# A change to a kernel

A Trainium2 kernel in raw Bass. Each change is traced through the code before it is run; then its result is given, and at the end why.

## The inputs

The reference program's inputs, by name, type and shape:

~~~text
L0_attn_hidden_states: float32 [8, 256, 256]
L0_attn_Wi: float32 [256, 256]
L0_attn_Wf: float32 [256, 256]
L0_attn_Wg: float32 [256, 256]
L0_attn_g_norm_weight: float32 [256]
L0_attn_Wo: float32 [256, 256]
L0_ffn_gate_w: float32 [8, 256]
L0_ffn_router_bias: float32 [8]
L0_ffn_W1: float32 [8, 256, 176]
L0_ffn_W3: float32 [8, 256, 176]
L0_ffn_W2: float32 [8, 176, 256]
L0_ffn_sw1: float32 [352, 256]
L0_ffn_sw3: float32 [352, 256]
L0_ffn_sw2: float32 [256, 352]
L1_attn_Wq: float32 [256, 256]
L1_attn_bq: float32 [256]
L1_attn_Wk: float32 [256, 256]
L1_attn_bk: float32 [256]
L1_attn_Wv: float32 [256, 256]
L1_attn_bv: float32 [256]
L1_attn_Wo: float32 [256, 256]
L1_attn_bo: float32 [256]
L1_ffn_gate_w: float32 [256, 16]
L1_ffn_expert_bias: float32 [16]
L1_ffn_shared_gate_w: float32 [256, 128]
L1_ffn_shared_up_w: float32 [256, 128]
L1_ffn_shared_down_w: float32 [128, 256]
L1_ffn_experts_gate_up: float32 [16, 256, 256]
L1_ffn_experts_down: float32 [16, 128, 256]
~~~

## The kernel

This version passes the check below. Parts that the changes do not touch are left out, as marked.

~~~python
import numpy as np
import concourse.bass as bass
from concourse import mybir
from contextlib import ExitStack
F32 = mybir.dt.float32
F16 = mybir.dt.float16
I32 = mybir.dt.int32
ALU = mybir.AluOpType
ACT = mybir.ActivationFunctionType
AX = mybir.AxisListType
P = 128
D = 256
# ... lines 13 to 18 left out
NTT = T // P
GT = 4
NG = NTT // GT
# ... lines 22 to 41 left out
def macaron_kernel(nc, a, out):
    ctx = ExitStack()
    with ctx:
# ... lines 45 to 48 left out
        X = sb("X", [P, NTT, D])
        XT = sb("XT", [P, KD, T])
        XN = sb("XN", [P, NTT, D])
        Y2 = sb("Y2", [P, NTT, D])
# ... lines 53 to 92 left out
        wts = sb("wts", [P, 2, NTT])
# ... lines 94 to 160 left out
        marked = Y2[:, :, :].rearrange("p t d -> p (t d)").bitcast(F16)
# ... lines 162 to 201 left out
        for n in ("f0", "h", "f1", "a"):
# ... lines 203 to 212 left out
            elif n == "h":
# ... lines 214 to 244 left out
        def stage(number, kind, prev):
            nd = BY_DVE[kind]
            copies = NTT if kind == "h" else 2 * NG
            totals = dict(stats=NTT, aggr=NG, stdev=NG, rstd=NG, xn_dve=NG * nd, xn_act=NG * (GT - nd),
                          xT_psum=copies, xT=copies)
# ... lines 250 to 253 left out
            if mixes:
                m = LAYERS[kind]["m"]
                nk, tiles = len(m.KS), m.TILES
                totals |= dict(combined1=NTT, slotted=NG, rows_out=16 * 2 * NTT, rl_psum=NG, rl_copied=NG, lg_psum=NG, scored=NG,
                               route=ROUTE_STEPS, both=NG, carried=NG, pos_psum=NG, listed=1, list_psum=1, experts=1, starts=1, closed=1,
                               up=NG * nk, silu=NG * nk, hid=NG * nk, down=NTT, shared_added=NTT)
                if prev is None:
# ... lines 261 to 263 left out
                                              "r_hT", "r_down", "r_y")}
                lists = dict(row_in=[16 * turns(tiles, q) for q in range(R)], y_out=[16 * turns(tiles, q) for q in range(R)],
                             y_in=[32] * (2 * NG))
            elif kind == "h":
                totals |= {k: KD * NG for k in ("f_psum", "i_psum", "g_psum", "keep", "in_", "si", "sq", "t1",
                                                "t2", "scan", "gw", "so", "t3", "t")}
                totals |= dict(ms_psum=NG, ms=NG // 2, rms=NG // 2, o_psum=NTT)
            else:
                totals |= dict(q_psum=B, q=B * KD, k_psum=B, k=B * KD, v_psum=B, v=B, s_psum=B * KD,
                               f_psum=B * KD, fT=B * KD, o_psum=B, bo=NG, exp=B * 2 * HEADS, pm=B * 2 * HEADS)
                totals |= {k: B * HEADS for k in ("mx", "nm", "ri", "pT_psum")}
                totals |= dict(pT0=B * KD, pT1=B * KD)
            got = {k: count(k, n) for k, n in totals.items()}
            got |= {k: [count(f"{k}{q}", n) for q, n in enumerate(each)] for k, each in lists.items()}
            got |= dict(kind=kind, prev=prev, mixes=mixes, nd=nd, x_new=count(f"x_new{number % 2}", NTT))
            return got
        stages, prev = [], None
        kinds = ["f0", "h", "f0", "f1", "a", "f1"]
        for number, kind in enumerate(kinds):
            prev = stage(number, kind, prev)
            stages.append(prev)
        for s, follows in zip(stages, stages[1:] + [None]):
            s["next"] = follows
        EARLY = 2
        def early(s):
            return s["prev"] is not None and s["prev"]["kind"] == "a"
        def logits_bank(s, g):
# ... lines 291 to 296 stand in the diff
        out_stored = sem("out_stored")
        def normalised(eng, s, g, t):
            nd = s["nd"]
            if t < nd:
                eng.wait_ge(*s["xn_dve"](nd * g + t + 1))
            else:
                eng.wait_ge(*s["xn_act"]((GT - nd) * g + t - nd + 1))
        MAP_STEP = 5
        map_bank = bank[4 + (MAP_STEP - 1) % 2]
        HELD = {"f0": 2, "f1": 0}
        HELD_UP = {len(MOE0.KS): 11, len(MOE1.KS): NG}
        def down_bank(s, g, half):
            held = g - HELD[s["kind"]]
            return bank[(6, 7)[half] if held < 0 or held % 2 == 0 else (2, 4)[half]]
        def known(j):
            return isinstance(j, int)
        def after(j, n):
            return not known(j) or j >= n
        def rounds(eng, tiles, body, more=0, ahead=None):
            ahead = ahead or (lambda j, n: None)
            turned = (tiles - 2 * R) // R
            rest = 2 * R - 2 + turned * R
            ahead(0, 2 * R - 2)
            for j in range(2 * R - 2):
                body(j, j % R, j // R)
            with eng.Fori(1, turned + 1) as i:
                ahead(R * i + R - 2, R)
# ... lines 324 to 335 left out
        def _(sp):
            x_dram = a["x"].rearrange("(g t p) d -> g p t d", g=NG, p=P)
            def load_x(g):
                sp.dma_start(X[:, g * GT:(g + 1) * GT, :], x_dram[g]).then_inc(x_in[g], 16)
# ... lines 340 to 352 left out
            for n, s in enumerate(stages):
# ... lines 354 to 358 left out
                if s["prev"] is None:
# ... lines 360 to 371 left out
                def load_rows(j, q, r):
                    row = held["rows"][j - held["first"] if known(j) else (q - held["first"]) % R]
                    if known(j) and j == 0:
                        if s["prev"] is None:
# ... lines 376 to 386 left out
                for u in range(2 * NG):
                    sp.dma_start(XN[:, 2 * u:2 * u + 2, :], first[u]).then_inc(s["y_in"][u].sem, 16)
                    sp.dma_start(Y2[:, 2 * u:2 * u + 2, :], second[u]).then_inc(s["y_in"][u].sem, 16)
                if s["prev"] is None:
# ... lines 391 to 397 left out
            for u in range(2 * NG):
                sp.wait_ge(*last["x_new"](2 * (u + 1)))
                sp.dma_start(out_t[u], X[:, 2 * u:2 * u + 2, :]).then_inc(out_stored, 16)
            sp.wait_ge(out_stored, 16 * 2 * NG)
        @block.gpsimd
        def _(pool):
# ... lines 404 to 410 left out
            def in_turn(s, g, t):
                if early(s) and g == 0:
                    pool.wait_ge(*s["prev"]["s_psum"](12 + t))
                elif s["kind"] == "f0":
                    if g in (1, 2) and t == 0:
                        pool.wait_ge(*s["lg_psum"](g + 2))
                    elif g == 3 and t == 0:
                        pool.wait_ge(*s["up"](9))
                    elif g == 3 and t == 2:
                        pool.wait_ge(*s["down"](GT))
                elif t == 2:
                    if g in (1, 2) and not (early(s) and g == 2):
                        pool.wait_ge(*s["lg_psum"](g + 2))
                    elif g == 3:
                        pool.wait_ge(*s["up"](1))
            for n, s in enumerate(stages):
                if not s["mixes"]:
                    continue
                tiles = LAYERS[s["kind"]]["m"].TILES
                for g in range(NG):
                    pool.wait_ge(*s["slotted"](g + 1))
                    if n == 2 and g == 0:
                        pool.wait_ge(regions_zero, 16 * MAXE)
                    for i in range(GT * g, GT * (g + 1)):
                        in_turn(s, g, i - GT * g)
                        for k in range(2):
                            scatter(x_rows, slots[:, k, i:i + 1], XN[:, i, :], s["rows_out"])
                pool.wait_ge(*s["rows"](1))
                for j in range(tiles):
                    pool.wait_ge(*s["r_y"](j + 1))
                    scatter(y_rows[s["kind"]], f_rows[:, j:j + 1], ys[j % R], s["y_out"][j % R])
                follows = stages[n + 1] if n + 1 < len(stages) else None
                if follows and follows["kind"] == "a":
                    pool.wait_ge(*follows["xn_act"](NTT))
                    for g in range(NG):
                        span = slice(GT * g, GT * (g + 1))
                        pool.tensor_tensor(X[:, span, :], X[:, span, :], abo[:, :].unsqueeze(1).broadcast_to((P, GT, D)),
                                           ALU.add).then_inc(follows["bo"].sem, 1)
        @block.scalar
        def _(act):
            act.wait_ge(eps_set, 1)
            act.activation(unused[:, :], epsc[:, :], ACT.Sqrt)
            def stdev(s, g):
                act.wait_ge(*s["aggr"](g + 1))
                act.activation(sd[:, bass.ds(g * GT, GT)], mv[:, bass.ds(g * GT, GT), 1], ACT.Sqrt,
                               bias=epsc[:, :]).then_inc(s["stdev"].sem, 1)
            def normalise(s, g):
                act.wait_ge(*s["shift"](g + 1))
                for i in range(GT * g + s["nd"], GT * (g + 1)):
                    act.activation(XN[:, i, :], X[:, i, :], ACT.Identity, scale=rs[:, i:i + 1],
                                   bias=shift[:, i:i + 1]).then_inc(s["xn_act"].sem, 1)
            def copy_pair(s, g, h, b):
                act.wait_ge(*s["xT_psum"](2 * g + h + 1))
                at = (GT * g + 2 * h) * P
                act.activation(XT[:, :, at:at + 2 * P], bank[b][:, :].rearrange("p (k n) -> p k n", k=KD),
                               ACT.Copy).then_inc(s["xT"].sem, 1)
            def copy_pairs(s, g, banks):
                copy_pair(s, g, 0, banks[0])
                copy_pair(s, g, 1, banks[1])
            def copy_xT(s, g, t, banks=2):
                act.wait_ge(*s["xT_psum"](GT * g + t + 1))
                act.activation(XT[:, :, bass.ds((GT * g + t) * P, P)],
                               bank[t % banks][:, 0:D].rearrange("p (k n) -> p k n", k=KD),
                               ACT.Copy).then_inc(s["xT"].sem, 1)
            def logits(s, g):
                act.wait_ge(*s["rl_psum"](g + 1))
# ... lines 477 to 483 left out
            def mixture(s):
# ... lines 485 to 493 left out
                if not early(s):
                    stdev(s, 0)
                    normalise(s, 0)
                for g in range(EARLY if early(s) else 0, NG):
                    if not (early(s) and g == EARLY):
                        copy_pairs(s, g, (0, 1))
# ... lines 500 to 502 left out
                    if g == 0 and nk > 1:
                        stdev(s, g + 1)
# ... lines 505 to 507 left out
                    if g + 1 < NG and not (g == 0 and nk > 1):
                        stdev(s, g + 1)
                    if nk > 1 or early(s):
                        score(s, g)
                    if g + 1 < NG:
                        normalise(s, g + 1)
# ... lines 514 to 516 left out
                def xT(j, q, r):
# ... lines 518 to 532 left out
                def step(j, q, r):
                    if not known(j) or j < m.TILES:
                        silu(j, q, r)
                    if not known(j) or j + 2 < m.TILES:
                        xT(j + 2, (q + 2) % R, None)
                    if after(j, 2):
                        y(j - 2, (q - 2) % R, r if q >= 2 else r - 1)
                xT(0, 0, 0)
                xT(1, 1, 0)
# ... lines 542 to 544 left out
            def recurrence(s):
# ... lines 546 to 582 left out
                stdev(s, 0)
                for t in range(GT):
                    copy_xT(s, 0, t, banks=2)
                stdev(s, 1)
                for g in range(NG):
                    first(g)
                    if g + 2 < NG:
                        stdev(s, g + 2)
# ... lines 591 to 594 left out
            def attention(s):
                follows = s["next"]
                def queries(b, side):
                    act.wait_ge(*s["q_psum"](b + 1))
                    for c in range(KD):
                        act.activation(qT[:, side, c, :], bank[1][:, c * S:(c + 1) * S], ACT.Identity,
                                       bias=abq[:, c:c + 1]).then_inc(s["q"].sem, 1)
                def keys(b, side):
                    act.wait_ge(*s["k_psum"](b + 1))
                    for c in range(KD):
                        act.activation(kT[:, side, c, :], bank[1][:, c * S:(c + 1) * S], ACT.Identity,
                                       bias=abk[:, c:c + 1]).then_inc(s["k"].sem, 1)
                def exps(b, c):
                    for h in range(2):
                        n = HEADS * b + 2 * c + h
                        act.wait_ge(*s["nm"](n + 1))
                        if after(b, 1) or c:
                            act.wait_ge(*s["pT_psum"](n - 1))
                        for q in range(BT):
                            act.activation(pm[h][:, q, :], bank[2 + h][:, q * S:(q + 1) * S], ACT.Exp,
                                           scale=SCORE_SCALE, bias=nm[h][:, q:q + 1],
                                           accum_out=sm[h][:, q:q + 1]).then_inc(s["exp"].sem, 1)
                def copy_pT(b, c):
                    act.wait_ge(*s["pT_psum"](HEADS * b + 2 * c + 1))
                    if after(b, 1) or c:
                        act.wait_ge(*s["f_psum"](KD * b + c))
                    act.activation(pT[0], bank[4][:, :].rearrange("p (k n) -> p k n", k=2),
                                   ACT.Copy).then_inc(s["pT0"].sem, 1)
                def features(b, c, side):
                    act.wait_ge(*s["f_psum"](KD * b + c + 1))
                    act.activation(fT[:, side, c, :], bank[6][:, c * S:(c + 1) * S], ACT.Copy).then_inc(s["fT"].sem, 1)
                def step(b, side):
                    for c in range(KD):
                        pb, pc = before(b, c)
                        back = (b or c) and pb < B
                        g, at = ripe(b, c)
                        if back:
                            copy_pT(pb, pc)
                        if at == 3 and 0 <= g < EARLY:
# ... lines 634 to 641 stand in the diff
                            keys(b + 1, 1 - side)
                        if at == 2 and 0 <= g <= EARLY:
# ... lines 644 to 651 stand in the diff
                            normalise(follows, g)
                        if at == 2 and 0 <= g <= EARLY:
                            copy_pair(follows, g, 1, 1)
                        if at == 3 and 0 <= g < EARLY:
                            score(follows, g)
# ... lines 657 to 669 stand in the diff
                if s["mixes"]:
                    mixture(s)
                elif s["kind"] == "h":
                    recurrence(s)
                else:
                    attention(s)
        @block.tensor
        def _(pe):
            loaded(pe, "const")
            def transpose_x(s, g, t, banks=2):
                i = GT * g + t
                normalised(pe, s, g, t)
                if i >= banks:
                    pe.wait_ge(*s["xT"](i - banks + 1))
                for k in range(KD):
                    last = pe.transpose(bank[t % banks][:, k * P:(k + 1) * P], XN[:, i, k * P:(k + 1) * P], ident[:, :])
                last.then_inc(s["xT_psum"].sem, 1)
            def transpose_pair(s, g, h, b):
                for t in (2 * h, 2 * h + 1):
                    normalised(pe, s, g, t)
                    for k in range(KD):
                        at = k * 2 * P + t % 2 * P
                        last = pe.transpose(bank[b][:, at:at + P], XN[:, GT * g + t, k * P:(k + 1) * P], ident[:, :])
                last.then_inc(s["xT_psum"].sem, 1)
            def transpose_pairs(s, g, banks):
                for h in range(2):
                    if g:
                        pe.wait_ge(*s["xT"](2 * (g - 1) + h + 1))
                    transpose_pair(s, g, h, banks[h])
            def logits(s, g):
                L = LAYERS[s["kind"]]
                pe.wait_ge(*s["xT"](2 * (g + 1)))
# ... lines 702 to 710 left out
            def logits_back(s, g):
                pe.wait_ge(*s["rl_copied"](g + 1))
                if early(s) and g == EARLY:
                    pe.wait_ge(*s["prev"]["x_new"](NTT))
# ... lines 715 to 729 left out
            def mixture(s):
# ... lines 731 to 743 left out
                def shared_down(g):
                    pe.wait_ge(*s["hid"](nk * (g + 1)))
                    for h in range(2):
                        if g >= HELD[s["kind"]] + 2:
                            pe.wait_ge(*s["shared_added"](GT * (g - 2) + 2 * (h + 1)))
                        elif 0 < g < HELD[s["kind"]]:
# ... lines 750 to 770 left out
                for g in range(EARLY if early(s) else 0, NG):
                    if not (early(s) and g == EARLY):
# ... lines 773 to 780 left out
                    if g == 0:
# ... lines 782 to 784 left out
                        if s["prev"] is not None and s["prev"]["mixes"]:
                            pe.wait_ge(*s["prev"]["shared_added"](NTT))
# ... lines 787 to 810 left out
                def xT(j, q, r):
# ... lines 812 to 853 left out
                def step(j):
# ... lines 855 to 861 left out
                    if j + 2 < m.TILES:
                        xT(j + 2, (q + 2) % R, (j + 2) // R)
# ... lines 864 to 870 left out
                xT(0, 0, 0)
                xT(1, 1, 0)
# ... lines 873 to 879 left out
            def recurrence(s):
# ... lines 881 to 884 left out
                def project(g):
                    pe.wait_ge(*s["xT"](GT * (g + 1)))
# ... lines 887 to 910 left out
                def project_out(g):
                    pe.wait_ge(*s["t"](KD * (g + 1)))
                    for t in range(GT):
                        i = GT * g + t
                        if i >= 2:
                            pe.wait_ge(*s["x_new"](i - 1))
# ... lines 917 to 921 left out
                pe.wait_ge(*s["prev"]["shared_added"](NTT))
# ... lines 923 to 929 left out
            def attention(s):
                follows = s["next"]
# ... lines 932 to 938 left out
                def queries(b):
                    pe.wait_ge(*s["xT"](b + 1))
                    if after(b, 1):
                        pe.wait_ge(*s["k"](KD * b))
                    project(b, "wq", s["q_psum"])
                def keys(b):
                    pe.wait_ge(*s["q"](KD * (b + 1)))
                    g, at = ripe(b - 1, 1)
                    if at == 3 and 0 <= g < EARLY:
                        pe.wait_ge(*follows["xT"](2 * (g + 1)))
                    project(b, "wk", s["k_psum"])
                def values(b, side):
                    pe.wait_ge(*s["xT"](b + 1))
                    if after(b, 1):
                        pe.wait_ge(*s["v"](b))
                    if after(b, 3):
                        pe.wait_ge(*s["x_new"](BT * (b - 2)))
# ... lines 956 to 960 left out
                def scores(b, c, side):
                    if c == 0:
                        pe.wait_ge(*s["k"](KD * (b + 1)))
                    if b == 0 and c == 0:
                        pe.wait_ge(*s["prev"]["shared_added"](NTT))
# ... lines 966 to 991 left out
                    for k in range(BT):
                        for h in range(2):
                            at = (2 * c + h) * HD
                            last = pe.matmul(bank[6][h * HD:(h + 1) * HD, c * S:(c + 1) * S], vv[:, side, k, at:at + HD],
                                             pT[h][:, k, :], start=(k == 0), stop=(k == BT - 1))
                    last.then_inc(s["f_psum"].sem, 1)
                def project_out(b, side):
                    pe.wait_ge(*s["fT"](KD * (b + 1)))
                    if not known(b) or b + 2 < B:
                        pe.wait_ge(*s["v"](b + 3))
                    else:
                        pe.wait_ge(*s["x_new"](BT * b))
                    for t in range(BT):
                        for c in range(KD):
                            last = pe.matmul(bank[7][:, t * D:(t + 1) * D], fT[:, side, c, t * P:(t + 1) * P],
                                             aw["wo"][:, c, :], start=(c == 0), stop=(c == KD - 1))
                    last.then_inc(s["o_psum"].sem, 1)
                def step(b, side):
                    for c in range(KD):
                        ahead = b + 1 < B
                        pb, pc = before(b, c)
                        back = (b or c) and pb < B
                        g, at = ripe(b, c)
                        if b < B:
                            scores(b, c, side)
                        if at == 3 and 0 <= g < EARLY:
# ... lines 1018 to 1026 stand in the diff
                        if ahead and c == 1:
                            keys(b + 1)
                        if c == 1 and b:
                            project_out(b - 1, 1 - side)
                        if at == 1 and 0 < g <= EARLY:
                            positions(follows, g - 1)
# ... lines 1033 to 1038 stand in the diff
                        if at == 2 and 0 <= g <= EARLY:
                            pe.wait_ge(*s["q"](KD * min(b + 2, B)))
                            pe.wait_ge(*s["k"](KD * (min(b, B - 1) + 1)))
                            transpose_pair(follows, g, 1, 1)
                        if at == 3 and 0 <= g < EARLY:
                            logits_back(follows, g)
# ... lines 1045 to 1054 stand in the diff
                if s["mixes"]:
                    mixture(s)
                elif s["kind"] == "h":
                    recurrence(s)
                else:
                    attention(s)
        @block.vector
        def _(dve):
            def constants():
                loaded(dve, "const")
                for n in LAYERS:
                    below_region(n)
                dve.tensor_scalar(region[:, :], iota[:, 0:MAXE], float(SPACE), None, ALU.mult).then_inc(numbers_set, 1)
                dve.tensor_copy(tokens[:, :], tokens16[:, :]).then_inc(numbers_set, 1)
                dve.wait_ge(numbers_set, 2 + len(LAYERS))
            def below_region(n):
                E = LAYERS[n]["m"].E
                dve.tensor_scalar(below[n][:, :], iota[:, 0:E], float(E), None, ALU.subtract).then_inc(numbers_set, 1)
            def shared_add(s, g):
                for h in range(2):
                    dve.wait_ge(*s["down"](GT * g + 2 * (h + 1)))
                    for t in (2 * h, 2 * h + 1):
                        i = GT * g + t
                        dve.scalar_tensor_tensor(X[:, i, :], down_bank(s, g, h)[:, t % 2 * D:(t % 2 + 1) * D], 0.5, X[:, i, :],
                                                 ALU.mult, ALU.add).then_inc(s["shared_added"].sem, 1)
            def combine(s, g):
                late = 0 if s is stages[-1] else 1
                if g == late:
                    for held in range(HELD["f0"] if s["next"] and s["next"]["kind"] == "h" else NG - 1, NG):
# ... lines 1084 to 1097 stand in the diff
                else:
                    if s["prev"]["mixes"]:
                        combine(s["prev"], g)
                    dve.wait_ge(*s["prev"]["x_new"](GT * (g + 1)))
            def statistics(s, first, end):
                for i in range(first, end):
                    dve.bn_stats(st[:, i, :], X[:, i, :]).then_inc(s["stats"].sem, 1)
            def moments(s, g):
                statistics(s, GT * g, GT * (g + 1))
                aggregate(s, g)
            def aggregate(s, g):
                for i in range(GT * g, GT * (g + 1)):
                    dve.wait_ge(*s["stats"](i + 1))
                    last = dve.bn_aggr(mv[:, i, :], st[:, i, :])
                last.then_inc(s["aggr"].sem, 1)
            def scales(s, g):
                span = slice(GT * g, GT * (g + 1))
                dve.wait_ge(*s["stdev"](g + 1))
                dve.reciprocal(rs[:, span], sd[:, span]).then_inc(s["rstd"].sem, 1)
                dve.wait_ge(*s["rstd"](g + 1))
                dve.scalar_tensor_tensor(shift[:, span], mv[:, span, 0], -1.0, rs[:, span],
                                         ALU.mult, ALU.mult).then_inc(s["shift"].sem, 1)
            def normalise(s, g):
                for i in range(GT * g, GT * g + s["nd"]):
                    dve.tensor_scalar(XN[:, i, :], X[:, i, :], mv[:, i, 0:1], rs[:, i:i + 1],
                                      ALU.subtract, ALU.mult).then_inc(s["xn_dve"].sem, 1)
            def scale_all(s, g):
                span = slice(GT * g, GT * (g + 1))
                dve.wait_ge(*s["stdev"](g + 1))
                dve.reciprocal(rs[:, span], sd[:, span]).then_inc(s["rstd"].sem, 1)
                dve.wait_ge(*s["rstd"](g + 1))
                normalise(s, g)
            def routing(s):
# ... lines 1131 to 1149 left out
                def choose(g, first=True, second=True):
                    span = slice(GT * g, GT * (g + 1))
                    if first:
# ... lines 1153 to 1156 left out
                        chain(dve.tensor_tensor(sel, by_expert(f_score, g),
                                                L["bias"][:, :].unsqueeze(1).broadcast_to((P, GT, E)), ALU.add))
                    for k in range(2):
# ... lines 1160 to 1162 left out
                        chain(dve.tensor_reduce(top, sel, AX.X, ALU.max))
                        chain(dve.tensor_tensor(tmp, sel, over_experts(top), ALU.is_equal))
                        chain(dve.tensor_tensor(tmp, tmp, numbers, ALU.mult))
                        chain(dve.tensor_reduce(least, tmp, AX.X, ALU.min))
                        chain(dve.tensor_tensor(one, numbers, over_experts(least), ALU.is_equal))
                        if k == 0:
                            chain(dve.scalar_tensor_tensor(sel, one, -BIG, sel, ALU.mult, ALU.add))
                    if second:
                        dve.tensor_tensor(f_m16[:, g, 0:GT * E].rearrange("p (t e) -> p t e", e=E), by_expert(f_oh[0], g),
                                          by_expert(f_oh[1], g), ALU.add).then_inc(s["both"].sem, 1)
                def place(g):
# ... lines 1174 to 1176 left out
                    chain(dve.tensor_tensor(pos, ranks, carry(g).unsqueeze(1).broadcast_to((P, GT, E)), ALU.add))
                    for k in range(2):
                        chain(dve.tensor_tensor(tmp, by_expert(f_oh[k], g), pos, ALU.mult))
                        chain(dve.tensor_reduce(f_slotf[:, k, span], tmp, AX.X, ALU.add))
                    dve.tensor_copy(slots[:, :, span], f_slotf[:, :, span]).then_inc(s["slotted"].sem, 1)
                    dve.tensor_tensor(f_carry[(g + 1) % 2][:, 0:E], carry(g), scores_bank(s, g)[:, P + GT * E:P + (GT + 1) * E],
                                      ALU.add).then_inc(s["carried"].sem, 1)
                    dve.wait_ge(*s["carried"](g + 1))
                def tile_lists():
# ... lines 1186 to 1188 left out
                    if s["prev"] is None:
                        dve.tensor_copy(f_end[:, 0:E], carry(NG)).then_inc(s["ends"].sem, 1)
                    chain(dve.scalar_tensor_tensor(f_cnt[:, 0:E], carry(NG), float(P - 1), region[:, 0:E], ALU.add, ALU.subtract))
                    chain(dve.tensor_scalar(tiles_i, f_cnt[:, 0:E], 7, None, ALU.arith_shift_right))
                    chain(dve.tensor_copy(tiles_f, tiles_i))
                    chain(dve.tensor_tensor_scan(cum, ones[:, 0:E], tiles_f, 0.0, ALU.mult, ALU.add))
                    chain(dve.tensor_scalar(ge, cum, after_tile, None, ALU.is_lt))
                    chain(dve.tensor_reduce(eid, ge, AX.X, ALU.add))
                    chain(dve.tensor_tensor(ge, ge, tiles_f, ALU.mult))
                    chain(dve.tensor_reduce(first, ge, AX.X, ALU.add))
                    chain(dve.scalar_tensor_tensor(first, eid, float(SPACE // P), first, ALU.mult, ALU.subtract))
                    chain(dve.tensor_scalar(first, first, after_tile, -1.0, ALU.add, ALU.add))
                    chain(dve.tensor_scalar(eid, eid, float(E - 1), None, ALU.min))
                    chain(dve.scalar_tensor_tensor(first, first, float(E * SPACE // P), first, ALU.is_lt, ALU.mult))
                    dve.tensor_scalar(f_list[:, 1:2], first, float(P), None, ALU.mult).then_inc(s["listed"].sem, 1)
# ... lines 1204 to 1207 left out
                def weights():
                    tall = f_top
                    for k in range(2):
                        chain(dve.tensor_tensor(every, oh[k], score, ALU.mult))
                        chain(dve.tensor_reduce(tall[:, k, :], every, AX.X, ALU.add))
                    chain(dve.tensor_tensor(f_sum, tall[:, 0, :], tall[:, 1, :], ALU.add))
                    if s["kind"] == "f0":
                        chain(dve.tensor_scalar(f_sum, f_sum, 1e-12, None, ALU.max))
                    else:
                        chain(dve.tensor_scalar(f_sum, f_sum, 1e-20, None, ALU.add))
                    chain(dve.reciprocal(f_sum, f_sum))
                    for k in range(2):
                        chain(dve.scalar_tensor_tensor(wts[:, k, :], tall[:, k, :], 0.5, f_sum, ALU.mult, ALU.mult))
                def close_slots():
# ... lines 1222 to 1225 left out
                    chain(dve.scalar_tensor_tensor(base, region[:, 0:E], -1.0 / P, base, ALU.mult, ALU.add))
                    for k in range(2):
                        chain(dve.tensor_tensor(every, oh[k], base.unsqueeze(1).broadcast_to((P, NTT, E)), ALU.mult))
                        chain(dve.tensor_reduce(f_adj[:, k, :], every, AX.X, ALU.add))
                    dve.scalar_tensor_tensor(si, f_adj.rearrange(flat), float(P), f_slotf.rearrange(flat),
                                             ALU.mult, ALU.add).then_inc(s["closed"].sem, 1)
# ... lines 1232 to 1239 left out
                def mark(k, first, end):
# ... lines 1241 to 1250 left out
                    last = dve.tensor_tensor(f_tok16[k][:, first:end, 0:NT], hi,
                                             tokens16[:, first:end].unsqueeze(2).broadcast_to((P, n, NT)), ALU.mult)
# ... lines 1253 to 1258 left out
                def rows():
# ... lines 1260 to 1262 left out
                    chain(dve.tensor_tensor(full, both[:, 0, :], both[:, 1, :], ALU.add))
                    chain(dve.scalar_tensor_tensor(empty, full, 0.0, spare[:, 0:NT], ALU.is_equal, ALU.mult))
                    chain(dve.tensor_scalar(second, both[:, 1, :], 0.0, float(T), ALU.is_gt, ALU.mult))
                    chain(dve.scalar_tensor_tensor(full, full, -1.0, second, ALU.add, ALU.add))
                    dve.tensor_tensor(f_rows[:, 0:NT], full, empty, ALU.add).then_inc(s["rows"].sem, 1)
                def shared_hidden(first, end):
                    for n in range(first, end):
# ... lines 1270 to 1274 left out
                        dve.tensor_tensor(f_HT[0:kp, n % HTS, :], f_sg[n % 2][0:kp, :], bank[4 + n % 2][0:kp, :],
                                          ALU.mult).then_inc(s["hid"].sem, 1)
# ... lines 1277 to 1280 left out
            def mixture(s):
# ... lines 1282 to 1288 left out
                def arrive(g):
                    taken(s, g)
                    moments(s, g)
                def finish(g):
                    scales(s, g)
                    normalise(s, g)
                if not early(s):
                    arrive(0)
                    if s["prev"] is None:
                        constants()
                    finish(0)
                if nk > 1:
                    for g in range(NG):
                        if g:
                            choose(g - 1)
                        if g + 1 < NG:
                            arrive(g + 1)
# ... lines 1306 to 1315 left out
                else:
                    for g in range(EARLY if early(s) else 0, NG):
                        if g + 1 < NG:
                            arrive(g + 1)
# ... lines 1320 to 1345 left out
                def hid(j, q, r):
# ... lines 1347 to 1349 left out
                    dve.tensor_tensor(hh[q % 2][:, 0:m.H], sg[q % 2][:, 0:m.H], bank[2 + q % 2][:, m.H:2 * m.H],
                                      ALU.mult).then_inc(s["r_hid"].sem, 1)
# ... lines 1352 to 1376 left out
            def recurrence(s):
                def front(g):
                    for c in range(KD):
                        n = KD * g + c
                        dve.wait_ge(*s["si"](n + 1))
                        dve.tensor_tensor(g_t1[c], g_si[c], bank[2 + (3 * n + 1) % 4][:, :], ALU.mult).then_inc(s["t1"].sem, 1)
                        dve.wait_ge(*s["t1"](n + 1))
                        dve.tensor_tensor(g_t1[c], g_t1[c], g_in[c], ALU.mult).then_inc(s["t2"].sem, 1)
                        dve.wait_ge(*s["t2"](n + 1))
                        for b in range(GW // S):
                            seq = slice(b * S, (b + 1) * S)
                            last = dve.tensor_tensor_scan(g_o[c][:, seq], g_keep[c][:, seq], g_t1[c][:, seq], 0.0,
                                                          ALU.mult, ALU.add)
                        last.then_inc(s["scan"].sem, 1)
                def back(g):
                    for c in range(KD):
                        n = KD * g + c
                        dve.wait_ge(*s["so"](n + 1))
                        dve.tensor_tensor(g_so[c], g_o[c], g_so[c], ALU.mult).then_inc(s["t3"].sem, 1)
# ... lines 1396 to 1399 left out
                        dve.tensor_tensor(g_t[:, g % 2, c, :], g_so[c], g_gw[c], ALU.mult).then_inc(s["t"].sem, 1)
# ... lines 1401 to 1405 left out
                def add_out(s, g):
                    for i in range(GT * g, GT * (g + 1)):
                        dve.wait_ge(*s["o_psum"](i + 1))
                        dve.scalar_tensor_tensor(X[:, i, :], bank[6 + i % 2][:, 0:D], g_rms[:, i:i + 1], X[:, i, :],
                                                 ALU.mult, ALU.add).then_inc(s["x_new"].sem, 1)
                for g in range(2):
                    taken(s, g)
                    moments(s, g)
                    scale_all(s, g)
                for g in range(NG):
                    front(g)
                    if g + 2 < NG:
                        taken(s, g + 2)
                        moments(s, g + 2)
# ... lines 1420 to 1428 left out
            def attention(s):
                loaded(dve, "a")
                follows = s["next"]
                r = ahead["routing"] = routing(follows)
                def values(b, side):
# ... lines 1434 to 1436 left out
                    dve.tensor_tensor(vv[:, side], bank[7][:, :].rearrange("p (t d) -> p t d", t=BT),
                                      abv[:, :].unsqueeze(1).broadcast_to((P, BT, D)), ALU.add).then_inc(s["v"].sem, 1)
                def maxima(b, c):
                    dve.wait_ge(*s["s_psum"](KD * b + c + 1))
                    for h in range(2):
                        n = HEADS * b + 2 * c + h
                        dve.tensor_reduce(mx[h], bank[2 + h][:, :].rearrange("p (q n) -> p q n", q=BT),
                                          AX.X, ALU.max).then_inc(s["mx"].sem, 1)
                        dve.wait_ge(*s["mx"](n + 1))
                        dve.tensor_scalar(nm[h], mx[h], -SCORE_SCALE, None, ALU.mult).then_inc(s["nm"].sem, 1)
# ... lines 1447 to 1450 left out
                    dve.tensor_copy(pT[1], bank[5][:, :].rearrange("p (k n) -> p k n", k=2)).then_inc(s["pT1"].sem, 1)
                def weights(b, c):
                    for h in range(2):
                        n = HEADS * b + 2 * c + h
                        dve.wait_ge(*s["exp"](BT * (n + 1)))
                        dve.reciprocal(ri[h], sm[h]).then_inc(s["ri"].sem, 1)
                        dve.wait_ge(*s["ri"](n + 1))
                        for q in range(BT):
                            dve.tensor_scalar(pm[h][:, q, :], pm[h][:, q, :], ri[h][:, q:q + 1], None,
                                              ALU.mult).then_inc(s["pm"].sem, 1)
                def add_out(b):
                    dve.wait_ge(*s["o_psum"](b + 1))
                    dve.wait_ge(*s["bo"](BT * b // GT + 1))
                    for t in range(BT):
                        x = X[:, BT * b + t, :]
                        dve.tensor_tensor(x, bank[7][:, t * D:(t + 1) * D], x, ALU.add).then_inc(s["x_new"].sem, 1)
                def step(b, side):
                    for c in range(KD):
                        if b < B:
                            maxima(b, c)
                        if c == 0 and b >= 2:
                            add_out(b - 2)
                        if c == 1 and b + 1 < B:
                            values(b + 1, 1 - side)
                        pb, pc = before(b, c)
                        g, at = ripe(b, c)
                        if c == 0 and b >= 3 and b % 2 and g <= EARLY:
                            dve.wait_ge(*s["x_new"](GT * (g + 1)))
                            statistics(follows, GT * g + 2, GT * (g + 1))
                            aggregate(follows, g)
                        elif c == 0 and b >= 2 and g + 1 <= EARLY:
                            dve.wait_ge(*s["x_new"](GT * (g + 1) + 2))
                            statistics(follows, GT * (g + 1), GT * (g + 1) + 2)
                        if (b or c) and pb < B:
                            copy_pT(pb, pc)
                        if at == 0 and 0 < g <= EARLY:
# ... lines 1487 to 1494 stand in the diff
                            r["choose"](g - 1, first=False)
                    if b == B:
                        add_out(b - 1)
                def arrive(g):
                    taken(s, g)
                    moments(s, g)
# ... lines 1501 to 1511 stand in the diff
            for s in stages:
                if s["mixes"]:
                    mixture(s)
                elif s["kind"] == "h":
                    recurrence(s)
                else:
                    attention(s)
            for g in range(NG):
                combine(stages[-1], g)
def constants():
    k = np.arange(P)
    return {
        "ident": np.eye(P, dtype=np.float32),
        "ones": np.ones((P, P), np.float32),
        "ones16": np.ones((P, P), np.float16),
        "before16": (k[:, None] < k[None, :]).astype(np.float16),
        "iota": np.broadcast_to(k.astype(np.float32), (P, P)).copy(),
        "tokens16": (1 + k[:, None] + P * np.arange(NTT)[None, :]).astype(np.float16),
        "spare": (2 * T + 1 + k[:, None] + P * np.arange(MOE1.TILES)[None, :]).astype(np.float32),
    }
def kernel(**inputs):
    import concourse.bacc as _bacc
    from concourse.bass_utils import run_bass_kernel_spmd as _run
    v = {k: np.asarray(x) for k, x in inputs.items()}
    def on_partitions(w):
        return np.ascontiguousarray(np.moveaxis(w.reshape(-1, P, *w.shape[1:]), 0, 1))
# ... lines 1538 to 1575 left out
~~~

## The check

Each version is built for the chip and then run in the instruction-level simulator with its race detector on. The run must end, and the outputs must be finite and agree with the reference within bounds. A version can fail by a data race, a semaphore race, a deadlock, NaN or inf, wrong values, a read of memory that it has not written, or a refusal by the build. The simulator fills memory that was never written with NaN and refuses most reads of bytes that still belong to an earlier tile.

## Change 1, to the kernel above

~~~diff
--- before.py
+++ after.py
@@ -291,6 +291,7 @@
             return bank[0 if early(s) and g < EARLY else 6]
         def scores_bank(s, g):
             return bank[0][:, P:] if early(s) and g < EARLY else bank[7][:, :]
+        TRANSPOSED_AT = {0: 1, 2: 2, 3: 3}
         def ripe(b, c):
             h = 2 * b + c - 6
             return (h // 4, h % 4) if h >= 0 else (-1, 0)
@@ -634,8 +635,8 @@
                             logits(follows, g)
                         if b < B:
                             exps(b, c)
-                        if b in (1, 2):
-                            copy_pair(s, b + 1, c, 0)
+                        if b in TRANSPOSED_AT:
+                            copy_pair(s, TRANSPOSED_AT[b], c, 0)
                         if c == 0 and b + 1 < B:
                             queries(b + 1, 1 - side)
                         if c == 1 and b + 1 < B:
@@ -644,8 +645,8 @@
                             copy_pair(follows, g, 0, 0)
                         if back:
                             features(pb, pc, side if c else 1 - side)
-                        if b < 2 and c == 0:
-                            normalise(s, 2 + b)
+                        if b in (1, 2):
+                            (stdev, normalise)[c](s, b + 1)
                         if at == 0 and 0 <= g <= EARLY:
                             stdev(follows, g)
                         if at == 1 and 0 <= g <= EARLY:
@@ -657,13 +658,10 @@
                 stdev(s, 0)
                 normalise(s, 0)
                 copy_pairs(s, 0, (0, 6))
+                queries(0, 0)
                 stdev(s, 1)
-                queries(0, 0)
-                stdev(s, 2)
+                keys(0, 0)
                 normalise(s, 1)
-                copy_pairs(s, 1, (0, 6))
-                keys(0, 0)
-                stdev(s, 3)
                 sequences(step)
                 step(B, 0)
             for s in stages:
@@ -1018,9 +1016,9 @@
                             logits(follows, g)
                         if back:
                             transpose_weights(pb, pc)
-                        if b in (1, 2):
-                            pe.wait_ge(*s["xT"](2 * (b + 1) + c))
-                            transpose_pair(s, b + 1, c, 0)
+                        if b in TRANSPOSED_AT:
+                            pe.wait_ge(*s["xT"](2 * TRANSPOSED_AT[b] + c))
+                            transpose_pair(s, TRANSPOSED_AT[b], c, 0)
                         if ahead and c == 0:
                             queries(b + 1)
                             values(b + 1, 1 - side)
@@ -1033,6 +1031,8 @@
                         if at == 2 and 0 <= g <= EARLY:
                             if g:
                                 placed(follows, g)
+                            else:
+                                pe.wait_ge(*s["xT"](2 * NG))
                             transpose_pair(follows, g, 0, 0)
                         if back:
                             features(pb, pc, side if c else 1 - side)
@@ -1045,10 +1045,8 @@
                 loaded(pe, follows["kind"] + "_router")
                 transpose_pairs(s, 0, (0, 6))
                 queries(0)
-                transpose_pairs(s, 1, (0, 6))
                 keys(0)
                 values(0, 0)
-                pe.wait_ge(*s["xT"](GT))
                 sequences(step)
                 step(B, 0)
             for s in stages:
@@ -1084,14 +1082,16 @@
                         shared_add(s, held)
                 dve.wait_ge(*s["shared_added"](GT * (g + 1)))
                 for u in (2 * g, 2 * g + 1):
-                    dve.wait_ge(*s["y_in"][u](32))
-                    for i in (2 * u, 2 * u + 1):
-                        dve.scalar_tensor_tensor(X[:, i, :], XN[:, i, :], wts[:, 0, i:i + 1], X[:, i, :],
-                                                 ALU.mult, ALU.add).then_inc(s["combined1"].sem, 1)
-                    for i in (2 * u, 2 * u + 1):
-                        dve.wait_ge(*s["combined1"](i + 1))
-                        dve.scalar_tensor_tensor(X[:, i, :], Y2[:, i, :], wts[:, 1, i:i + 1], X[:, i, :],
-                                                 ALU.mult, ALU.add).then_inc(s["x_new"].sem, 1)
+                    combine_pair(s, u)
+            def combine_pair(s, u):
+                dve.wait_ge(*s["y_in"][u](32))
+                for i in (2 * u, 2 * u + 1):
+                    dve.scalar_tensor_tensor(X[:, i, :], XN[:, i, :], wts[:, 0, i:i + 1], X[:, i, :],
+                                             ALU.mult, ALU.add).then_inc(s["combined1"].sem, 1)
+                for i in (2 * u, 2 * u + 1):
+                    dve.wait_ge(*s["combined1"](i + 1))
+                    dve.scalar_tensor_tensor(X[:, i, :], Y2[:, i, :], wts[:, 1, i:i + 1], X[:, i, :],
+                                             ALU.mult, ALU.add).then_inc(s["x_new"].sem, 1)
             def taken(s, g):
                 if s["prev"] is None:
                     dve.wait_ge(x_in[g], 16)
@@ -1487,8 +1487,15 @@
                             r["choose"](g - 1, second=False)
                         if at == 1 and 0 <= g <= EARLY:
                             scales(follows, g)
+                        if c == 1 and b in (1, 2):
+                            scales(s, b + 1)
                         if b < B:
                             weights(b, c)
+                        if c == 0 and b in (1, 2):
+                            dve.wait_ge(*s["prev"]["x_new"](GT * (b + 2)))
+                            moments(s, b + 1)
+                        if 2 * b + c < NG:
+                            combine_pair(s["prev"], NG + 2 * b + c)
                         if at == 1 and 0 < g <= EARLY:
                             r["place"](g - 1)
                         if at == 0 and 0 < g <= EARLY:
@@ -1501,11 +1508,7 @@
                 arrive(0)
                 scales(s, 0)
                 arrive(1)
-                arrive(2)
                 scales(s, 1)
-                arrive(3)
-                scales(s, 2)
-                scales(s, 3)
                 values(0, 0)
                 sequences(step)
                 step(B, 0)
~~~

### Trace

1. The hunks in order.
- `TRANSPOSED_AT = {0: 1, 2: 2, 3: 3}` is added: attention step b to group g.
- ScalarE step: `copy_pair(s, TRANSPOSED_AT[b], c, 0)` replaces the pairs of groups 2 and 3 at b = 1, 2 (bank 0, `XT`, `xT`).
- ScalarE step: `(stdev, normalise)[c](s, b + 1)` at b = 1, 2 replaces `normalise(s, 2 + b)` at b = 0, 1 (`sd`, `XN`, `stdev`, `xn_act`).
- ScalarE prologue: `stdev` of groups 2 and 3 and the group 1 pair copies leave; `queries` and `keys` move.
- TensorE step: transposes into bank 0 at b = 0, 2, 3 with new `xT` thresholds.
- TensorE step: `pe.wait_ge(*s["xT"](2 * NG))` is added before the follower's first pair.
- TensorE prologue: the group 1 pairs and the wait on `xT(GT)` leave.
- VectorE: `combine_pair` is split out of `combine`.
- VectorE step: `scales(s, b + 1)`, `moments(s, b + 1)` and `combine_pair(s["prev"], NG + 2 * b + c)` are added.
- VectorE prologue: `arrive(2)`, `arrive(3)`, `scales(s, 2)` and `scales(s, 3)` leave.

2. Sizes. `in_turn` treats g = 3 as a group, and `bank[1][:, c * S:(c + 1) * S]` with two chunks in 512 fp32 columns fits S = 256, so BT = 2. `x_new` totals NTT, with BT per sequence. NG = 4 gives NTT = 16 and B = 8. The Pool wait `follows["xn_act"](NTT)` against the total `NG * (GT - nd)` requires nd = 0 for attention, so ScalarE normalises all 16 tiles. This agrees with the absence of any VectorE `normalise` in the attention prologue.

3. Does the pair order serve `queries`? Pairs 1 and 2 come in the prologue, 3 and 4 at b = 0, 5 and 6 at b = 2, 7 and 8 at b = 3. `queries(b + 1)` at step b waits for `xT(b + 2)`: b = 0 needs 2, b = 1 needs 3, b = 2 needs 4, b = 3 needs 5, b = 6 needs 8. Each of these pairs is transposed and copied in an earlier step or the prologue. This closes.

4. Bank reuse by the transposes. At b = 0, TensorE waits for `xT(2)` and then `xT(3)`; at b = 2 for 4 and 5; at b = 3 for 6 and 7. Every earlier copy of bank 0 has finished at each write. The removed wait for `xT(4)` also guarded bank 6 before `features` writes it. Bank 6 now holds only pair 2, and `xT(2)` is waited for at step (0,0), ahead of the first `features` at (0,1). This closes.

5. Was the wait on `shared_added` lost for groups 2 and 3? The prologue's `combine` at g = 1 runs `shared_add(s, 3)` and waits only for `shared_added(8)`. `combine_pair` then updates `X` tiles 8 to 15 on the same VectorE, and the Trainium skill's VectorE page says that DRAIN does not make a same-engine read-after-write safe. However, `scores(0, 0)` on TensorE waits for `*s["prev"]["shared_added"](NTT)`, and `maxima(0, 0)` waits for `s_psum(1)` before the first `combine_pair`. The chain orders the updates, so this closes.

6. The combine counts. Steps (0,0), (0,1), (1,0), (1,1) run u = 4, 5, 6, 7, which take `x_new` from 8 to 10, 12, 14, 16. `moments(s, 2)` at (1,0) waits for `x_new(12)`, reached at (0,1). `moments(s, 3)` at (2,0) waits for `x_new(16)`, reached at (1,1). Both are met. The `XN` reads of each pair precede `x_new`, then statistics, `aggr`, `stdev`, `shift` and ScalarE's overwrite, so that order holds too.

7. Group 2's chain at b = 1. VectorE (1,0) runs `weights(1, 0)`, then `moments(s, 2)`, giving `aggr(3)`. ScalarE (1,0) runs `stdev(s, 2)`. VectorE (1,1) runs `scales(s, 2)`, giving `shift(3)`. ScalarE (1,1) runs `normalise(s, 2)`, which raises `xn_act` to 12. VectorE's `weights(1, 0)` needs `exps(1, 0)`, issued earlier in ScalarE's step than `stdev`. No cycle forms, and TensorE's group 2 transposes at b = 2 can run.

8. Group 3's chain at b = 2 needs `moments(s, 3)` in VectorE (2,0), `stdev(s, 3)` in ScalarE (2,0), `scales(s, 3)` in VectorE (2,1) and `normalise(s, 3)` in ScalarE (2,1). Only after the last does `xn_act` reach 16. Who waits for 16 before that? Pool does: `pool.wait_ge(*follows["xn_act"](NTT))` precedes the loop that adds `abo` and increments `bo`. No `bo` increment, even for group 0, comes before all 16 normalisations.

9. Who waits for `bo`? VectorE `add_out(b)` has `dve.wait_ge(*s["bo"](BT * b // GT + 1))`. The step calls it by `if c == 0 and b >= 2: add_out(b - 2)`. At (2,0) this is `add_out(0)`, which waits for `bo(1)`. In the step's code it stands right after `maxima`, ahead of the new `moments(s, 3)` in the same half-step and ahead of `scales(s, 3)` in the next.

10. The cycle with values. VectorE at (2,0) waits for `bo` = 1, which is 0. Pool waits for `xn_act` = 16, which can reach only 12. ScalarE's `normalise(s, 3)` waits for `shift(4)`, and before it `stdev(s, 3)` waits for `aggr(4)`; `aggr` and `shift` stand at 3. Both missing increments are VectorE instructions behind its own blocked wait. In the old code every `scales` stood in the prologue and `normalise(s, 3)` ran at b = 1, so `xn_act` reached 16 without passing `add_out(0)`.

11. Could another producer break it? The body of `sequences` is left out, but the order of (2,0) before (2,1), and of `add_out` before `moments` in (2,0), is fixed inside `step`. The printed Pool code under `follows["kind"] == "a"` has one wait and one `bo` loop, and no hunk touches it. `o_psum(1)`, the other wait in `add_out(0)`, is met: `project_out(0)` runs at TensorE (1,1) with `v(3)` from `values(2)`. The stop is therefore at `bo`.

12. Remaining places. The prologue reorder is consistent: `keys(0)` on TensorE waits for `q(2)`, and ScalarE issues `queries(0, 0)` first. The added `xT(8)` wait comes at g = 0, at = 2, which is b = 4; pairs 7 and 8 are copied at b = 3, so it would be met if reached.

13. Weighing. Bank reuse, pair counts and the combine order close through waits. The `bo` cycle depends on no timing and is met on every schedule at VectorE's attention step (2,0). The forecast is a deadlock among VectorE, Pool and ScalarE, with TensorE stalling behind them.

Verdict before the run: it deadlocks (chance of passing: 3 in 100).

### Result

The version deadlocked.

~~~text
DeadlockException: Deadlock detected!
simulate(): machine quiescent with 32 timeline(s) still parked — deadlock:
  core 0 I-10388: parked on SemWait { wait: SyncWait { sync_type: semaphore, id: 187, ant_name: Some("x_new0"), wait_mode: sem_ge_imm, wait_value: Some(34), wait_reg: None }, receive_overhead_ns: 29 }
  core 0 I-1082: parked on SemWait { wait: SyncWait { sync_type: semaphore, id: 141, ant_name: Some("starts"), wait_mode: sem_ge_imm, wait_value: Some(4), wait_reg: None }, receive_overhead_ns: 0 }
  core 0 I-14857: parked on SemWait { wait: SyncWait { sync_type: semaphore, id: 215, ant_name: Some("bo"), wait_mode: sem_ge_imm, wait_value: Some(1), wait_reg: None }, receive_overhead_ns: 7 }
[cut]
~~~

## Trying a fix

Steps 8 to 10 found it: the cut message shows bo parked at 1, and x_new0 at 34 fits TensorE's `values(3)`. Pool needs per-group waits. The moved `moments(s, 3)` also follows the follower's statistics on the shared `stats` count, so it must move ahead.

~~~diff
--- before.py
+++ after.py
@@ -443,6 +443,6 @@
                 follows = stages[n + 1] if n + 1 < len(stages) else None
                 if follows and follows["kind"] == "a":
-                    pool.wait_ge(*follows["xn_act"](NTT))
                     for g in range(NG):
+                        pool.wait_ge(*follows["xn_act"](GT * (g + 1)))
                         span = slice(GT * g, GT * (g + 1))
                         pool.tensor_tensor(X[:, span, :], X[:, span, :], abo[:, :].unsqueeze(1).broadcast_to((P, GT, D)),
@@ -1475,4 +1475,7 @@
                         pb, pc = before(b, c)
                         g, at = ripe(b, c)
+                        if c == 0 and b in (1, 2):
+                            dve.wait_ge(*s["prev"]["x_new"](GT * (b + 2)))
+                            moments(s, b + 1)
                         if c == 0 and b >= 3 and b % 2 and g <= EARLY:
                             dve.wait_ge(*s["x_new"](GT * (g + 1)))
@@ -1492,7 +1495,4 @@
                         if b < B:
                             weights(b, c)
-                        if c == 0 and b in (1, 2):
-                            dve.wait_ge(*s["prev"]["x_new"](GT * (b + 2)))
-                            moments(s, b + 1)
                         if 2 * b + c < NG:
                             combine_pair(s["prev"], NG + 2 * b + c)
~~~

`xn_act(4)` comes from the prologue, so `bo(1)` no longer needs group 3, and each group's bias still follows its normalisation. At (2,0) `moments(s, 3)` now precedes `statistics(follows, 0, 2)`, whose two increments would have met `stats(13)` and `stats(14)` early. Its `x_new(16)` is produced at (1,1). The remaining risk is a left-out alias of `XN`, `Y2` or `wts` with attention buffers, or a left-out wait; most printed chains close. Chance of passing: 77 in 100.

The patched version passed the check.

The pass confirms that the waits now close in the simulator; the patched version was not run on a chip. It cures the fault and keeps the change's split of groups 2 and 3. The moved `moments` also runs ahead of `copy_pT` and `weights` at (1,0), where no follower statistics required it. That hunk was not tested alone, so the `stats` fault is not proven, and its shared counter rests on the left-out `count`.

## Why change 1 failed

The deciding rule comes from the code: an engine's later instruction cannot satisfy its own earlier wait. The old kernel had the same Pool wait, but computed every `scales` in the prologue and ran `normalise(s, 3)` at b = 1, ahead of `add_out(0)`. A chip would hang too: the waits are unsatisfiable in any timing.

The trace in hindsight. The forecast was right. Steps 8 to 10 decided it, and they hold.

One likely fault was missed. At (2,0) `statistics(follows, 0, 2)` stood before `moments(s, 3)`. If `stats` is one counter across stages, the follower's two increments come before the four that `aggregate` counts, so its last wait, `stats(16)`, could be met with tiles 14 and 15 still unwritten. No run reached that as a fault of its own: the deadlock comes first, and the patched version issues `moments(s, 3)` before those statistics.

Step 11 left the body of `sequences` unseen. The cycle at `bo` needs only the order inside `step`, but the claim that `o_psum(1)` is met also takes it that `sequences` runs the steps in order of b.

To carry over. When work moves from a prologue into a pipelined step, check each whole-stage wait on another engine, such as `xn_act(NTT)`, for a result that the step awaits before the moved work. Also check that each increment of a shared counter for the next stage is ordered after the moved increments, or after the wait that counts them.
